# A change to a kernel

A Trainium2 kernel in raw Bass. Each change is traced through the code before it is run; then its result is given, and at the end why.

## The inputs

From the reference program:

~~~python
kernel_name = 'mk_adj_preln_d1_adj_r2_c89a44'
~~~

The reference program's inputs, by name, type and shape:

~~~text
x: float32 [128, 128, 128]
adj: int32 [128, 128, 128]
nodemask: float32 [128, 128]
L0_gnn_W_fwd: float32 [128, 128]
L0_gnn_W_bwd: float32 [128, 128]
L0_gnn_W_loop: float32 [128, 128]
L0_gnn_Wg_fwd: float32 [128, 128]
L0_gnn_Wg_bwd: float32 [128, 128]
L0_gnn_Wg_loop: float32 [128, 128]
L0_gnn_b_fwd: float32 [39, 128]
L0_gnn_b_bwd: float32 [39, 128]
L0_gnn_b_loop: float32 [1, 128]
L0_gnn_bg_fwd: float32 [39, 128]
L0_gnn_bg_bwd: float32 [39, 128]
L0_gnn_bg_loop: float32 [1, 128]
~~~

## The kernel

This version passes the check below. Parts that the changes do not touch are left out, as marked.

~~~python
from contextlib import ExitStack
import numpy as np
import concourse.bass as bass
from concourse import mybir
FP32, FP32R, BF16, INT32 = mybir.dt.float32, mybir.dt.float32r, mybir.dt.bfloat16, mybir.dt.int32
ALU = mybir.AluOpType
ACT = mybir.ActivationFunctionType
AX = mybir.AxisListType
EPS = 1e-5
GROUP = 4
CHUNK = 2
UNROLL = 4
MASKS = 4
REL_BLOCK = 3
def build(nc, x, adj, W_fwd, W_bwd, W_loop, Wg_fwd, Wg_bwd, Wg_loop,
          b_fwd, b_bwd, b_loop, bg_fwd, bg_bwd, bg_loop, out):
    B, N, D = x.shape
    NREL = b_fwd.shape[0]
    assert N == 128 and D == 128 and B % (GROUP * CHUNK) == 0 and NREL % REL_BLOCK == 0
    GROUPS = B // GROUP
    CHUNKS = GROUPS // CHUNK
    GC = GROUP * D
    CG = GROUP * CHUNK
    CC = CG * D
    STORES = CHUNKS - 1 + CHUNK
    STATS, COEF, NORM, HT, PROD, MASK = 6, 4, 3, 2, 1, 1
    FILL_TO = -1
    LOOP_FROM = 4
    LOOP_TO = LOOP_FROM + (GROUPS - STATS - LOOP_FROM) // UNROLL * UNROLL
    assert LOOP_TO > LOOP_FROM
    LOAD_AHEAD = 8
    ctx = ExitStack()
    with ctx:
        def sb(name, shape, dt=FP32):
            return ctx.enter_context(nc.sbuf_tensor(name, shape, dt))
        def sem(name):
            return ctx.enter_context(nc.semaphore(name))
        SIDE = max(B * D, 2 * NREL * D + 36 * D)
        x_all = sb("x_all", [128, SIDE])
        adj_all = sb("adj_all", [128, SIDE], INT32)
        xn = sb("xn", [128, 2, GC])
        hT_hi = sb("hT_hi", [128, 2, GC], FP32R)
        hT_lo = sb("hT_lo", [128, 2, GC], FP32R)
        gate = sb("gate", [128, 2, GC])
        vals = sb("vals", [128, 2, GC])
        mask = sb("mask", [128, MASKS, GROUP * N])
        stats = sb("stats", [128, 2, CG, 6])
        sum_neg = sb("sum_neg", [128, CG])
        diff = sb("diff", [128, CG])
        diff_sq = sb("diff_sq", [128, CG])
        squares = sb("squares", [128, CG])
        var4 = sb("var4", [128, CG])
        mean_neg = sb("mean_neg", [128, 2, CG])
        var_eps = sb("var_eps", [128, 2, CG])
        rstd = sb("rstd", [128, 2, CG])
        shift = sb("shift", [128, 2, CG])
        minus_half = sb("minus_half", [128, CG])
        ident = sb("ident", [128, 128])
        ones = sb("ones", [128, 128])
        w_raw = sb("w_raw", [128, 2, 128])
        w_gT = sb("w_gT", [128, 128])
        w_hi = sb("w_hi", [128, 2 * D], FP32R)
        w_lo = sb("w_lo", [128, 2 * D], FP32R)
        ones_r = sb("ones_r", [128, 128], FP32R)
        bias_rows = sb("bias_rows", [128, 2, 2 * D], FP32R)
        bias_in = sb("bias_in", [2, 2, D])
        bias_hi = sb("bias_hi", [2, 2 * D], FP32R)
        past = sb("past", [2, 1])
        zeros = sb("zeros", [128, 4 * D])
# ... lines 70 to 73 left out
        psum = ctx.enter_context(nc.psum_tensor("psum", [128, 8 * 512], FP32))
        bank = [psum[:, n * 512:n * 512 + 512] for n in range(8)]
        hT_ps, agg_ps = bank[0:2], bank[6:8]
        end_ps = bank[1]
        prod_ps = [psum[:, n * 1024:n * 1024 + 1024].rearrange("p (g a d) -> p g a d", g=GROUP, a=2)
                   for n in (1, 2)]
        x_loaded = [sem(f"x_loaded{n}") for n in range(2)]
        adj_loaded = [sem(f"adj_loaded{n}") for n in range(2)]
        x_first = sem("x_first")
        w_loaded = sem("w_loaded")
        bias_loaded = sem("bias_loaded")
        half_ready = sem("half_ready")
        past_step = sem("past_step")
        ident_step = sem("ident_step")
# ... lines 88 to 91 left out
        bias_hi_ready = sem("bias_hi_ready")
        ones_ready = sem("ones_ready")
        bias_step = sem("bias_step")
        first_step = sem("first_step")
        first_stats = sem("first_stats")
        first_rstd = sem("first_rstd")
        first_coef = sem("first_coef")
        stat_step = sem("stat_step")
        stats_ready = sem("stats_ready")
        rstd_ready = sem("rstd_ready")
        coef_ready = sem("coef_ready")
        normed = sem("normed")
        turned = sem("turned")
# ... lines 105 to 108 left out
        vals_ready = sem("vals_ready")
# ... lines 110 to 122 left out
        TABLE = NREL * D
        room = {"x": 0, "a": 0}
        def view(side, cols):
            base = x_all[:, :] if side == "x" else adj_f32
            at = room[side]
            room[side] += cols
            assert room[side] <= SIDE
            return base[:, at:at + cols]
        DIRS = (("fwd", W_fwd, Wg_fwd), ("bwd", W_bwd, Wg_bwd))
        b_tab = [view("x", TABLE) for _ in DIRS]
        bg_tab = [view("a", TABLE) for _ in DIRS]
        RB = REL_BLOCK * D
# ... lines 135 to 154 left out
        BLOCKS = NREL // REL_BLOCK
        UNITS = 2 * BLOCKS
# ... lines 157 to 179 left out
        def per_graph(ap):
            return ap.rearrange("p (g d) -> p g d", g=GROUP)
        def live(g):
            return not isinstance(g, int) or 0 <= g < GROUPS
        def late(g, slots=2):
            return not isinstance(g, int) or g >= slots
        def steps(eng, step, first, last):
            for t in range(first, LOOP_FROM):
                step(t, t // CHUNK, t % UNROLL)
            with eng.Fori(LOOP_FROM // CHUNK, (LOOP_TO - UNROLL) // CHUNK + 1, UNROLL // CHUNK) as c:
                for j in range(UNROLL):
                    step(c * CHUNK + j, c + j // CHUNK, (LOOP_FROM + j) % UNROLL)
            for t in range(LOOP_TO, last):
                step(t, t // CHUNK, t % UNROLL)
        def filling(t):
            return isinstance(t, int) and t < FILL_TO
        def is_number(g, n):
            return isinstance(g, int) and g == n
        def parts(g):
            if is_number(g, GROUPS - 1):
                return (range(0, GROUP // 2), True), (range(GROUP // 2, GROUP), False)
            return (range(GROUP), False),
        def chunk_after(c, phase, ahead):
            return c + (phase % CHUNK + ahead) // CHUNK
        def arrived(eng, loaded, c, phase):
            p = phase // CHUNK % 2
            eng.wait_ge(loaded[p], (c - p) * 8 + 16)
# ... lines 207 to 209 left out
            def load_tile(to, source, at, col, graphs, loaded):
                sp.dma_start(to[:, bass.ds(col, graphs * D)].rearrange("p (b d) -> p b d", b=graphs),
                             source[bass.ds(at, graphs), :, :].rearrange("b n d -> n b d")
                             ).then_inc(loaded, 16)
            def store_tile(at, col, graphs):
                sp.dma_start(out[bass.ds(at, graphs), :, :].rearrange("b n d -> n b d"),
                             x_all[:, bass.ds(col, graphs * D)].rearrange("p (b d) -> p b d", b=graphs)
                             ).then_inc(stored, 16)
            def places(c):
                if isinstance(c, int):
                    return c * CG, c * CC
                return sp.snap(c * CG), sp.snap(c * CC)
            def load(c, p):
                at, col = places(c)
                sp.wait_ge(x_loaded[p], (c - p) * 8)
                sp.wait_ge(adj_loaded[p], (c - p) * 8)
                load_tile(x_all, x, at, col, CG, x_loaded[p])
                load_tile(adj_all, adj, at, col, CG, adj_loaded[p])
            def store(c):
                at, col = places(c)
                sp.wait_ge(out_ready, c * CHUNK + CHUNK)
                store_tile(at, col, CG)
# ... lines 232 to 275 left out
        def _(pool):
            pool.dma_start(bias_in[:, 0, :], b_loop.to_broadcast([2, D])).then_inc(bias_loaded, 16)
            pool.dma_start(bias_in[:, 1, :], bg_loop.to_broadcast([2, D])).then_inc(bias_loaded, 16)
            pool.memset(minus_half[:, :], -0.5).then_inc(half_ready, 1)
            pool.memset(past[:, :], -1.0).then_inc(past_step, 1)
            pool.memset(ident[:, :], 0.0).then_inc(ident_step, 1)
            pool.wait_ge(past_step, 1)
            pool.affine_select(out=past[:, :], in_=past[:, :], compare_op=ALU.is_ge, fill=0.0,
                               base=-1, pattern=[[-1, 1]], channel_multiplier=1).then_inc(past_step, 1)
            pool.wait_ge(ident_step, 1)
            pool.affine_select(out=ident[:, :], in_=ident[:, :], compare_op=ALU.not_equal, fill=1.0,
                               base=0, pattern=[[-1, 128]], channel_multiplier=1).then_inc(ident_step, 1)
            pool.wait_ge(half_ready, 1)
            def power(p, cols, ready, at, done):
                pool.tensor_tensor(rstd[:, p, cols], var_eps[:, p, cols], minus_half[:, cols], ALU.pow
                                   ).then_inc(ready, 1)
                pool.wait_ge(ready, at)
                pool.tensor_tensor(shift[:, p, cols], mean_neg[:, p, cols], rstd[:, p, cols], ALU.mult
                                   ).then_inc(done, 1)
            def coefficients(c, p):
                pool.wait_ge(stats_ready, c + 1)
                if not isinstance(c, int) or c >= 2:
                    pool.wait_ge(normed, c * CHUNK - CHUNK)
                power(p, slice(GROUP if is_number(c, 0) else 0, CG), rstd_ready, c + 1, coef_ready)
            def edges(g, c, phase):
                if phase % CHUNK == 0:
                    arrived(pool, adj_loaded, c, phase)
                if late(g, MASKS):
                    pool.wait_ge(summed, g - (MASKS - 1))
                pool.tensor_copy(mask[:, phase % MASKS, :], adj_all[:, bass.ds(g * GC, GC)]
                                 ).then_inc(mask_ready, 1)
            def step(t, c, phase):
                if live(t + MASK):
                    edges(t + MASK, chunk_after(c, phase, MASK), (phase + MASK) % UNROLL)
                if phase % CHUNK == 0 and live(t + COEF):
                    coefficients(chunk_after(c, phase, COEF), (phase + COEF) // CHUNK % 2)
            pool.wait_ge(first_stats, 1)
            power(0, slice(0, GROUP), first_rstd, 1, first_coef)
            steps(pool, step, -COEF, GROUPS)
            pool.wait_ge(flag_ready, 1)
            with pool.If(pool.value_load(flag[0:1, 0:1], min_val=0, max_val=1) != 0):
                pool.iota(rel_int[:, :], pattern=[[1, NREL]], base=2, channel_multiplier=0
                          ).then_inc(rel_made, 1)
                with pool.Fori(0, B) as b:
                    pool.wait_ge(g_stat_step, b * 3 + 3)
                    pool.tensor_tensor(g_rstd[:, :], g_var[:, :], minus_half[:, 0:1], ALU.pow
                                       ).then_inc(g_rstd_ready, 1)
        @block.scalar
        def _(act):
            act.preload_act_table(ACT.Sigmoid)
            act.dma_start(w_raw[:, 0, :], W_loop).then_inc(w_loaded, 16)
            act.dma_start(w_raw[:, 1, :], Wg_loop).then_inc(w_loaded, 16)
            def normalise(g, c, phase, graphs):
                s, p = phase % 2, phase // CHUNK % 2
                if graphs[0] == 0:
                    if is_number(g, 0):
                        act.wait_ge(first_coef, 1)
                    elif phase % CHUNK == 0 or is_number(g, 1):
                        act.wait_ge(coef_ready, c + 1)
                    if late(g):
                        act.wait_ge(turned, g - 1)
                for j in graphs:
                    k = phase % CHUNK * GROUP + j
                    last = nc.scalar.activation(
                        xn[:, s, j * D:j * D + D], x_all[:, bass.ds(g * GC + j * D, D)], ACT.Identity,
                        bias=shift[:, p, k:k + 1], scale=rstd[:, p, k:k + 1])
                if graphs[-1] == GROUP - 1:
                    last.then_inc(normed, 1)
            def relu_turned(g, phase):
                s = phase % 2
                act.wait_ge(turned, g + 1)
                if late(g):
                    act.wait_ge(prod_ready, g - 1)
                nc.scalar.activation(hT_hi[:, s, :], hT_ps[s], ACT.Relu).then_inc(hi_ready, 1)
            def sigmoid(g, phase):
                s = phase % 2
                for graphs, more in parts(g):
                    if more:
                        act.wait_ge(half_prod, 1)
                    else:
                        act.wait_ge(prod_ready, g + 1)
                    if late(g):
                        act.wait_ge(vals_ready, g - 1)
                    some = slice(graphs[0], graphs[-1] + 1)
                    nc.scalar.activation(per_graph(gate[:, s, :])[:, some, :], prod_ps[s][:, some, 1, :],
                                         ACT.Sigmoid).then_inc(half_gate if more else gate_ready, 1)
            def watch(c, phase):
                arrived(act, adj_loaded, c, phase)
                nc.scalar.activation(junk[:, phase // CHUNK % 2, :], adj_all[:, bass.ds(c * CC, CC)], ACT.Abs,
                                     bias=minus_half[:, 0:1],
                                     accum_out=dist[:, bass.ds(c, 1)]).then_inc(dist_ready, 1)
            def step(t, c, phase):
                norm = (t + NORM, chunk_after(c, phase, NORM), (phase + NORM) % UNROLL)
                if filling(t):
                    if live(t + NORM):
                        normalise(*norm, range(GROUP))
                    if live(t + HT):
                        relu_turned(t + HT, (phase + HT) % UNROLL)
                    return
                if live(t):
                    sigmoid(t, phase)
                if live(t + NORM):
                    normalise(*norm, range(0, GROUP // 2))
                if live(t + HT):
                    relu_turned(t + HT, (phase + HT) % UNROLL)
                if live(t + NORM):
                    normalise(*norm, range(GROUP // 2, GROUP))
                if (phase + 1) % CHUNK == 0 and live(t + 1):
                    watch(chunk_after(c, phase, 1), (phase + 1) % UNROLL)
            act.wait_ge(bias_loaded, 32)
            nc.scalar.activation(bias_hi[:, :], bias_in[:, :, :].rearrange("p a d -> p (a d)"), ACT.Copy
                                 ).then_inc(bias_hi_ready, 1)
            act.wait_ge(w_turned, 1)
            nc.scalar.activation(w_gT[:, :], bank[6][:, 128:256], ACT.Copy).then_inc(w_gT_ready, 1)
            nc.scalar.activation(w_hi[:, 0:D], bank[6][:, 0:D], ACT.Copy).then_inc(w_hi_ready, 1)
            act.wait_ge(w_turned, 2)
            nc.scalar.activation(w_hi[:, D:2 * D], bank[7][:, 0:D], ACT.Copy).then_inc(w_hi_ready, 1)
            act.wait_ge(half_ready, 1)
            steps(act, step, -NORM, GROUPS)
            act.wait_ge(flag_ready, 1)
            with act.If(act.value_load(flag[0:1, 0:1], min_val=0, max_val=1) != 0):
                with act.Fori(0, B) as b:
                    act.wait_ge(g_turned, b + 1)
                    nc.scalar.activation(g_hT, bank[0][:, 0:D], ACT.Relu)
                    nc.scalar.activation(g_adjT, bank[1][:, 0:N], ACT.Copy).then_inc(g_hT_ready, 1)
                    act.wait_ge(g_prod, b + 1)
                    nc.scalar.activation(g_P, bank[2][:, 0:3 * D], ACT.Copy)
                    nc.scalar.activation(g_G, bank[3][:, 0:3 * D], ACT.Copy).then_inc(g_PG, 1)
                    act.wait_ge(l_in_ready, b + 1)
                    nc.scalar.activation(g_gate[2], g_gatein[2], ACT.Sigmoid).then_inc(l_gate_ready, 1)
                    with act.Fori(0, BLOCKS) as k:
                        for d in range(2):
                            act.wait_ge(g_in_ready, b * UNITS + k * 2 + (d + 1))
                            nc.scalar.activation(g_gate[d], g_gatein[d], ACT.Sigmoid
                                                 ).then_inc(g_gate_ready, 1)
        @block.vector
        def _(dve):
            nc.vector.memset(ones[:, :], 1.0).then_inc(ones_ready, 1)
            nc.vector.memset(zeros[:, :], 0.0).then_inc(bias_step, 1)
            dve.wait_ge(ones_ready, 1)
            nc.vector.tensor_copy(ones_r[:, :], ones[:, :]).then_inc(ones_ready, 1)
            dve.wait_ge(bias_step, 1)
            nc.vector.tensor_copy(bias_rows[:, :, :].rearrange("p a d -> p (a d)"), zeros[:, :]
                                  ).then_inc(bias_step, 1)
            def row_stats(g, c, phase):
                p = phase // CHUNK % 2
                if is_number(g, 0):
                    dve.wait_ge(x_first, 16)
                elif phase % CHUNK == 0 or is_number(g, 1):
                    arrived(dve, x_loaded, c, phase)
                for j in range(GROUP):
                    k = phase % CHUNK * GROUP + j
                    last = nc.vector.bn_stats(stats[:, p, k, :], x_all[:, bass.ds(g * GC + j * D, D)])
                if is_number(g, 0):
                    last.then_inc(first_step, 1)
                elif phase % CHUNK == CHUNK - 1:
                    last.then_inc(stat_step, 1)
            def sums(p, cols, step, at):
                st = stats[:, p, cols, :]
                dve.wait_ge(step, at)
                nc.vector.scalar_tensor_tensor(out=sum_neg[:, cols], in0=st[:, :, 1], scalar=-1.0,
                                               in1=st[:, :, 4], op0=ALU.mult, op1=ALU.subtract)
                nc.vector.tensor_tensor(squares[:, cols], st[:, :, 2], st[:, :, 5], ALU.add)
                nc.vector.tensor_tensor(diff[:, cols], st[:, :, 1], st[:, :, 4], ALU.subtract
                                        ).then_inc(step, 1)
            def mean(p, cols, step, at):
                dve.wait_ge(step, at + 1)
                nc.vector.tensor_tensor(diff_sq[:, cols], diff[:, cols], diff[:, cols], ALU.mult
                                        ).then_inc(step, 1)
                nc.vector.tensor_scalar(mean_neg[:, p, cols], sum_neg[:, cols], 0.5, None, ALU.mult)
            def variance(p, cols, step, at):
                dve.wait_ge(step, at + 2)
                nc.vector.scalar_tensor_tensor(out=var4[:, cols], in0=squares[:, cols], scalar=4.0 / D,
                                               in1=diff_sq[:, cols], op0=ALU.mult, op1=ALU.add
                                               ).then_inc(step, 1)
            def variance_eps(p, cols, step, at, ready):
                dve.wait_ge(step, at + 3)
                nc.vector.tensor_scalar(var_eps[:, p, cols], var4[:, cols], 0.25, EPS, ALU.mult, ALU.add
                                        ).then_inc(ready, 1)
            def messages(g, phase):
                s = phase % 2
                for graphs, more in parts(g):
                    if more:
                        dve.wait_ge(half_gate, 1)
                    else:
                        dve.wait_ge(gate_ready, g + 1)
                    if late(g):
                        dve.wait_ge(summed, g - 1)
                    some = slice(graphs[0], graphs[-1] + 1)
                    nc.vector.tensor_tensor(per_graph(vals[:, s, :])[:, some, :], prod_ps[s][:, some, 0, :],
                                            per_graph(gate[:, s, :])[:, some, :], ALU.mult
                                            ).then_inc(half_vals if more else vals_ready, 1)
            def low_part(g, phase):
                s = phase % 2
                dve.wait_ge(hi_ready, g + 1)
                if late(g):
                    dve.wait_ge(prod_ready, g - 1)
                nc.vector.scalar_tensor_tensor(out=hT_lo[:, s, :], in0=hT_ps[s], scalar=0.0,
                                               in1=hT_hi[:, s, :].bitcast(FP32), op0=ALU.max,
                                               op1=ALU.subtract).then_inc(hT_ready, 1)
            def output(g, phase):
                s = phase % 2
                for graphs, more in parts(g):
                    if more:
                        dve.wait_ge(half_summed, 1)
                    else:
                        dve.wait_ge(summed, g + 1)
                    at, size = graphs[0] * D, len(graphs) * D
                    sums_ps = (end_ps if at else agg_ps[s])[:, at:at + size]
                    cols = x_all[:, bass.ds(g * GC + at, size)]
                    done = nc.vector.scalar_tensor_tensor(out=cols, in0=sums_ps, scalar=0.0, in1=cols,
                                                          op0=ALU.max, op1=ALU.add)
                    if not more:
                        done.then_inc(out_ready, 1)
            def split_bias():
                dve.wait_ge(past_step, 2)
                dve.wait_ge(bias_hi_ready, 1)
                dve.wait_ge(bias_step, 2)
                for n in range(2):
                    nc.vector.scalar_tensor_tensor(
                        out=bias_rows[0:2, n, :], in0=bias_hi[:, :].bitcast(FP32), scalar=past[:, 0:1],
                        in1=bias_in[:, :, :].rearrange("p a d -> p (a d)"), op0=ALU.mult, op1=ALU.add
                    ).then_inc(bias_step, 1)
            def split_weights():
                for n in range(2):
                    dve.wait_ge(w_hi_ready, n + 1)
                    nc.vector.tensor_tensor(w_lo[:, n * D:n * D + D], bank[6 + n][:, 0:D],
                                            w_hi[:, n * D:n * D + D].bitcast(FP32), ALU.subtract
                                            ).then_inc(w_lo_ready, 1)
            def step(t, c, phase):
                g, cg, ph = t + STATS, chunk_after(c, phase, STATS), (phase + STATS) % UNROLL
                p = ph // CHUNK % 2
                chunk_done = live(g) and ph % CHUNK == CHUNK - 1
                of = (p, slice(GROUP if is_number(cg, 0) else 0, CG), stat_step, cg * 4 + 1)
                if filling(t):
                    if live(t + HT):
                        low_part(t + HT, (phase + HT) % UNROLL)
                    row_stats(g, cg, ph)
                    if is_number(g, 0):
                        of = (0, slice(0, GROUP), first_step, 1)
                        sums(*of)
                        mean(*of)
                        variance(*of)
                        variance_eps(*of, first_stats)
                    elif chunk_done:
                        if cg >= 2:
                            dve.wait_ge(coef_ready, cg - 1)
                        sums(*of)
                        mean(*of)
                        variance(*of)
                        variance_eps(*of, stats_ready)
                    if t == -3:
                        split_weights()
                        split_bias()
                    return
                if live(g):
                    row_stats(g, cg, ph)
                if live(t):
                    messages(t, phase)
                if chunk_done:
                    sums(*of)
                if live(t - 1):
                    output(t - 1, (phase - 1) % UNROLL)
                if chunk_done:
                    dve.wait_ge(coef_ready, cg - 1)
                    mean(*of)
                    variance(*of)
                if live(t + HT):
                    low_part(t + HT, (phase + HT) % UNROLL)
                if chunk_done:
                    variance_eps(*of, stats_ready)
            steps(dve, step, -STATS, GROUPS + 1)
            dve.wait_ge(dist_total, 1)
            nc.vector.reduce_sum(dist_sum[:, :], bank[0][0:1, 0:CHUNKS], axis=AX.X).then_inc(flag_step, 1)
            dve.wait_ge(flag_step, 1)
            nc.vector.tensor_scalar(flag[:, :], dist_sum[:, :], 0.5 * B * N * N, None, ALU.is_gt).then_inc(flag_ready, 1)
            dve.wait_ge(flag_ready, 1)
            with dve.If(dve.value_load(flag[0:1, 0:1], min_val=0, max_val=1) != 0):
# ... lines 554 to 567 left out
                def wide(ap, n):
                    return ap.unsqueeze(1).to_broadcast([128, n, D])
                def blocks(ap, n):
                    return ap.rearrange("p (r d) -> p r d", r=n)
                with dve.Fori(0, B) as b:
# ... lines 573 to 614 left out
                    nc.vector.scalar_tensor_tensor(out=g_out, in0=bank[4][:, 0:D], scalar=0.0, in1=g_x,
                                                   op0=ALU.max, op1=ALU.add).then_inc(g_out_ready, 1)
        @block.tensor
        def _(pe):
            def turn_weights(raw_w, raw_g, gT, ready, copied, at):
                nc.tensor.transpose(bank[6][:, 0:128], raw_w, ident[:, :])
                nc.tensor.transpose(bank[6][:, 128:256], raw_g, ident[:, :]).then_inc(ready, 1)
                pe.wait_ge(copied, at)
                nc.tensor.matmul(bank[7][:, 0:128], raw_w, gT, start=True, stop=True).then_inc(ready, 1)
            pe.wait_ge(ident_step, 2)
            pe.wait_ge(w_loaded, 32)
            turn_weights(w_raw[:, 0, :], w_raw[:, 1, :], w_gT[:, :], w_turned, w_gT_ready, 1)
            def turn_rows(g, phase):
                s = phase % 2
                pe.wait_ge(normed, g + 1)
                if late(g):
                    pe.wait_ge(hT_ready, g - 1)
                for j in range(GROUP):
                    last = nc.tensor.transpose(hT_ps[s][:, j * N:j * N + N], xn[:, s, j * D:j * D + D],
                                               ident[:, :])
                last.then_inc(turned, 1)
            def products(g, phase):
                s = phase % 2
                pe.wait_ge(hT_ready, g + 1)
                if late(g):
                    pe.wait_ge(vals_ready, g - 1)
                for q in range(0, GROUP, 2):
                    nc.tensor.matmul(prod_ps[s][:, q:q + 2, :, :], ones_r[:, :], bias_rows[:, :, :],
                                     start=True, stop=False)
                    for j in (q, q + 1):
                        hi, lo = (h[:, s, j * N:j * N + N] for h in (hT_hi, hT_lo))
                        to = prod_ps[s][:, j, :, :]
                        nc.tensor.matmul(to, hi, w_hi[:, :], start=False, stop=False)
                        nc.tensor.matmul(to, hi, w_lo[:, :], start=False, stop=False)
                        last = nc.tensor.matmul(to, lo, w_hi[:, :], start=False, stop=(j == q + 1))
                    if is_number(g, GROUPS - 1) and q == 0:
                        last.then_inc(half_prod, 1)
                last.then_inc(prod_ready, 1)
            def aggregate(g, phase):
                s = phase % 2
                pe.wait_ge(mask_ready, g + 1)
                for graphs, more in parts(g):
                    to = end_ps if graphs[0] else agg_ps[s]
                    if more:
                        pe.wait_ge(half_vals, 1)
                    else:
                        pe.wait_ge(vals_ready, g + 1)
                    if late(g) and not graphs[0]:
                        pe.wait_ge(out_ready, g - 1)
                    for j in graphs:
                        last = nc.tensor.matmul(to[:, j * D:j * D + D],
                                                mask[:, phase % MASKS, j * N:j * N + N],
                                                vals[:, s, j * D:j * D + D], start=True, stop=True)
                    last.then_inc(half_summed if more else summed, 1)
            def step(t, c, phase):
                if live(t + HT):
                    turn_rows(t + HT, (phase + HT) % UNROLL)
                if live(t + PROD):
                    if is_number(t, -PROD):
                        pe.wait_ge(w_lo_ready, 2)
                        pe.wait_ge(ones_ready, 2)
                        pe.wait_ge(bias_step, 4)
                    products(t + PROD, (phase + PROD) % UNROLL)
                if live(t):
                    aggregate(t, phase)
            steps(pe, step, -HT, GROUPS)
            pe.wait_ge(dist_ready, CHUNKS)
            pe.wait_ge(hT_ready, GROUPS)
            nc.tensor.matmul(bank[0][0:1, 0:CHUNKS], ones[:, 0:1], dist[:, :], start=True, stop=True
                             ).then_inc(dist_total, 1)
            pe.wait_ge(flag_ready, 1)
            with pe.If(pe.value_load(flag[0:1, 0:1], min_val=0, max_val=1) != 0):
                pe.wait_ge(tab_loaded, 16 * 10)
                for d in range(2):
                    if d:
                        pe.wait_ge(g_setup, 2)
                    turn_weights(g_wraw[:, 2 * d * D:2 * d * D + D],
                                 g_wraw[:, 2 * d * D + D:2 * d * D + 2 * D],
                                 g_wgT[:, d * D:d * D + D], g_w_turned, g_setup, 2 * d + 1)
                pe.wait_ge(g_setup, 4)
                with pe.Fori(0, B) as b:
                    pe.wait_ge(g_normed, b + 1)
# ... lines 697 to 714 left out
_INS = ["x", "adj", "L0_gnn_W_fwd", "L0_gnn_W_bwd", "L0_gnn_W_loop", "L0_gnn_Wg_fwd", "L0_gnn_Wg_bwd",
        "L0_gnn_Wg_loop", "L0_gnn_b_fwd", "L0_gnn_b_bwd", "L0_gnn_b_loop", "L0_gnn_bg_fwd",
        "L0_gnn_bg_bwd", "L0_gnn_bg_loop"]
def kernel(**inputs):
# ... lines 719 to 722 left out
    for name in _INS:
        a = np.ascontiguousarray(inputs[name])
        arrays[f"in_{name}"] = a
        args.append(nc.dram_tensor(f"in_{name}", a.shape, mybir.dt.from_np(a.dtype), kind="ExternalInput").ap())
    out = nc.dram_tensor("out", arrays["in_x"].shape, FP32, kind="ExternalOutput").ap()
# ... lines 728 to 731 left out
~~~

## The check

Each version is built for the chip and then run in the instruction-level simulator with its race detector on. The run must end, and the outputs must be finite and agree with the reference within bounds. A version can fail by a data race, a semaphore race, a deadlock, NaN or inf, wrong values, a read of memory that it has not written, or a refusal by the build. The simulator fills memory that was never written with NaN and refuses most reads of bytes that still belong to an earlier tile. The race detector takes semaphore waits and drains, with what follows from them, as order. Queue order serves between TensorE's matmuls and transposes, except in the row-tile case below; on another engine it does not order a compute instruction's write after an earlier compute instruction's read, whatever the distance. It also counts as data races, when nothing orders them, two engines on one PSUM bank and 32-partition quadrant, reads included; two matmuls from different row tiles of one tiling mode into one bank and quadrant; and two Pool instructions in which different Q7 cores both read or both write the same 16 partitions, the cores being counted from each operand's start partition. A wait on an engine's compute instruction covers its earlier compute instructions. Most reads of SBUF or PSUM bytes last written under another tensor's name are refused, padding included.

## Change 1, to the kernel above

~~~diff
--- before.py
+++ after.py
@@ -24,7 +24,7 @@
     CC = CG * D
     STORES = CHUNKS - 1 + CHUNK
     STATS, COEF, NORM, HT, PROD, MASK = 6, 4, 3, 2, 1, 1
-    FILL_TO = -1
+    PAIRS = CG // 2
     LOOP_FROM = 4
     LOOP_TO = LOOP_FROM + (GROUPS - STATS - LOOP_FROM) // UNROLL * UNROLL
     assert LOOP_TO > LOOP_FROM
@@ -44,16 +44,10 @@
         gate = sb("gate", [128, 2, GC])
         vals = sb("vals", [128, 2, GC])
         mask = sb("mask", [128, MASKS, GROUP * N])
-        stats = sb("stats", [128, 2, CG, 6])
-        sum_neg = sb("sum_neg", [128, CG])
-        diff = sb("diff", [128, CG])
-        diff_sq = sb("diff_sq", [128, CG])
-        squares = sb("squares", [128, CG])
-        var4 = sb("var4", [128, CG])
+        stats = sb("stats", [128, 2, PAIRS, 6])
         mean_neg = sb("mean_neg", [128, 2, CG])
         var_eps = sb("var_eps", [128, 2, CG])
         rstd = sb("rstd", [128, 2, CG])
-        shift = sb("shift", [128, 2, CG])
         minus_half = sb("minus_half", [128, CG])
         ident = sb("ident", [128, 128])
         ones = sb("ones", [128, 128])
@@ -61,11 +55,7 @@
         w_gT = sb("w_gT", [128, 128])
         w_hi = sb("w_hi", [128, 2 * D], FP32R)
         w_lo = sb("w_lo", [128, 2 * D], FP32R)
-        ones_r = sb("ones_r", [128, 128], FP32R)
-        bias_rows = sb("bias_rows", [128, 2, 2 * D], FP32R)
-        bias_in = sb("bias_in", [2, 2, D])
-        bias_hi = sb("bias_hi", [2, 2 * D], FP32R)
-        past = sb("past", [2, 1])
+        bias_all = sb("bias_all", [128, 2, D])
         zeros = sb("zeros", [128, 4 * D])
         junk = sb("junk", [128, 2, CC], BF16)
         dist = sb("dist", [128, CHUNKS])
@@ -83,22 +73,20 @@
         w_loaded = sem("w_loaded")
         bias_loaded = sem("bias_loaded")
         half_ready = sem("half_ready")
-        past_step = sem("past_step")
         ident_step = sem("ident_step")
         w_turned = sem("w_turned")
         w_gT_ready = sem("w_gT_ready")
         w_hi_ready = sem("w_hi_ready")
         w_lo_ready = sem("w_lo_ready")
-        bias_hi_ready = sem("bias_hi_ready")
+        zeros_ready = sem("zeros_ready")
+        bits_set = sem("bits_set")
+        seeded = sem("seeded")
         ones_ready = sem("ones_ready")
-        bias_step = sem("bias_step")
-        first_step = sem("first_step")
         first_stats = sem("first_stats")
-        first_rstd = sem("first_rstd")
+        first_var = sem("first_var")
         first_coef = sem("first_coef")
-        stat_step = sem("stat_step")
         stats_ready = sem("stats_ready")
-        rstd_ready = sem("rstd_ready")
+        var_ready = sem("var_ready")
         coef_ready = sem("coef_ready")
         normed = sem("normed")
         turned = sem("turned")
@@ -191,8 +179,6 @@
                     step(c * CHUNK + j, c + j // CHUNK, (LOOP_FROM + j) % UNROLL)
             for t in range(LOOP_TO, last):
                 step(t, t // CHUNK, t % UNROLL)
-        def filling(t):
-            return isinstance(t, int) and t < FILL_TO
         def is_number(g, n):
             return isinstance(g, int) and g == n
         def parts(g):
@@ -274,44 +260,55 @@
                 sp.wait_ge(g_stored, 16 * B + 16)
         @block.gpsimd
         def _(pool):
-            pool.dma_start(bias_in[:, 0, :], b_loop.to_broadcast([2, D])).then_inc(bias_loaded, 16)
-            pool.dma_start(bias_in[:, 1, :], bg_loop.to_broadcast([2, D])).then_inc(bias_loaded, 16)
+            pool.memset(ident[:, :], 0.0).then_inc(ident_step, 1)
             pool.memset(minus_half[:, :], -0.5).then_inc(half_ready, 1)
-            pool.memset(past[:, :], -1.0).then_inc(past_step, 1)
-            pool.memset(ident[:, :], 0.0).then_inc(ident_step, 1)
-            pool.wait_ge(past_step, 1)
-            pool.affine_select(out=past[:, :], in_=past[:, :], compare_op=ALU.is_ge, fill=0.0,
-                               base=-1, pattern=[[-1, 1]], channel_multiplier=1).then_inc(past_step, 1)
             pool.wait_ge(ident_step, 1)
             pool.affine_select(out=ident[:, :], in_=ident[:, :], compare_op=ALU.not_equal, fill=1.0,
                                base=0, pattern=[[-1, 128]], channel_multiplier=1).then_inc(ident_step, 1)
             pool.wait_ge(half_ready, 1)
-            def power(p, cols, ready, at, done):
-                pool.tensor_tensor(rstd[:, p, cols], var_eps[:, p, cols], minus_half[:, cols], ALU.pow
-                                   ).then_inc(ready, 1)
-                pool.wait_ge(ready, at)
-                pool.tensor_tensor(shift[:, p, cols], mean_neg[:, p, cols], rstd[:, p, cols], ALU.mult
+            def coefficients(p, lo, hi, var_done, at, done):
+                st = stats[:, p, lo // 2:hi // 2, :].rearrange("p k (e f) -> p k e f", e=2)
+                pool.tensor_scalar(var_eps[:, p, lo:hi].rearrange("p (k e) -> p k e", e=2), st[:, :, :, 2],
+                                   1.0 / D, EPS, ALU.mult, ALU.add).then_inc(var_done, 1)
+                pool.tensor_scalar(mean_neg[:, p, lo:hi].rearrange("p (k e) -> p k e", e=2), st[:, :, :, 1],
+                                   -1.0, 0.0, ALU.mult, ALU.add)
+                pool.wait_ge(var_done, at)
+                pool.tensor_tensor(rstd[:, p, lo:hi], var_eps[:, p, lo:hi], minus_half[:, lo:hi], ALU.pow
                                    ).then_inc(done, 1)
-            def coefficients(c, p):
-                pool.wait_ge(stats_ready, c + 1)
-                if not isinstance(c, int) or c >= 2:
-                    pool.wait_ge(normed, c * CHUNK - CHUNK)
-                power(p, slice(GROUP if is_number(c, 0) else 0, CG), rstd_ready, c + 1, coef_ready)
-            def edges(g, c, phase):
-                if phase % CHUNK == 0:
-                    arrived(pool, adj_loaded, c, phase)
-                if late(g, MASKS):
+            def normalise(g):
+                s, p = g % 2, g // CHUNK % 2
+                if g == 0:
+                    pool.wait_ge(first_coef, 1)
+                elif g % CHUNK == 0 or g == 1:
+                    pool.wait_ge(coef_ready, g // CHUNK + 1)
+                if g >= 2:
+                    pool.wait_ge(turned, g - 1)
+                for j in range(GROUP):
+                    k = g % CHUNK * GROUP + j
+                    last = pool.tensor_scalar(
+                        xn[:, s, j * D:j * D + D], x_all[:, g * GC + j * D:g * GC + j * D + D],
+                        mean_neg[:, p, k:k + 1], rstd[:, p, k:k + 1], ALU.add, ALU.mult)
+                last.then_inc(normed, 1)
+            def edges(g):
+                if g % CHUNK == 0:
+                    arrived(pool, adj_loaded, g // CHUNK, g % UNROLL)
+                if g >= MASKS:
                     pool.wait_ge(summed, g - (MASKS - 1))
-                pool.tensor_copy(mask[:, phase % MASKS, :], adj_all[:, bass.ds(g * GC, GC)]
+                pool.tensor_copy(mask[:, g % MASKS, :], adj_all[:, g * GC:g * GC + GC]
                                  ).then_inc(mask_ready, 1)
-            def step(t, c, phase):
+            pool.wait_ge(first_stats, 1)
+            coefficients(0, 0, GROUP, first_var, 1, first_coef)
+            for t in range(-NORM, GROUPS):
+                if live(t + NORM):
+                    normalise(t + NORM)
+                if t == -NORM or (t % CHUNK == 0 and live(t + COEF)):
+                    c = (t + COEF) // CHUNK
+                    pool.wait_ge(stats_ready, c + 1)
+                    if c >= 2:
+                        pool.wait_ge(normed, c * CHUNK - CHUNK)
+                    coefficients(c % 2, GROUP if c == 0 else 0, CG, var_ready, c + 1, coef_ready)
                 if live(t + MASK):
-                    edges(t + MASK, chunk_after(c, phase, MASK), (phase + MASK) % UNROLL)
-                if phase % CHUNK == 0 and live(t + COEF):
-                    coefficients(chunk_after(c, phase, COEF), (phase + COEF) // CHUNK % 2)
-            pool.wait_ge(first_stats, 1)
-            power(0, slice(0, GROUP), first_rstd, 1, first_coef)
-            steps(pool, step, -COEF, GROUPS)
+                    edges(t + MASK)
             pool.wait_ge(flag_ready, 1)
             with pool.If(pool.value_load(flag[0:1, 0:1], min_val=0, max_val=1) != 0):
                 pool.iota(rel_int[:, :], pattern=[[1, NREL]], base=2, channel_multiplier=0
@@ -325,28 +322,20 @@
             act.preload_act_table(ACT.Sigmoid)
             act.dma_start(w_raw[:, 0, :], W_loop).then_inc(w_loaded, 16)
             act.dma_start(w_raw[:, 1, :], Wg_loop).then_inc(w_loaded, 16)
-            def normalise(g, c, phase, graphs):
-                s, p = phase % 2, phase // CHUNK % 2
-                if graphs[0] == 0:
-                    if is_number(g, 0):
-                        act.wait_ge(first_coef, 1)
-                    elif phase % CHUNK == 0 or is_number(g, 1):
-                        act.wait_ge(coef_ready, c + 1)
-                    if late(g):
-                        act.wait_ge(turned, g - 1)
-                for j in graphs:
-                    k = phase % CHUNK * GROUP + j
-                    last = nc.scalar.activation(
-                        xn[:, s, j * D:j * D + D], x_all[:, bass.ds(g * GC + j * D, D)], ACT.Identity,
-                        bias=shift[:, p, k:k + 1], scale=rstd[:, p, k:k + 1])
-                if graphs[-1] == GROUP - 1:
-                    last.then_inc(normed, 1)
             def relu_turned(g, phase):
                 s = phase % 2
                 act.wait_ge(turned, g + 1)
                 if late(g):
                     act.wait_ge(prod_ready, g - 1)
                 nc.scalar.activation(hT_hi[:, s, :], hT_ps[s], ACT.Relu).then_inc(hi_ready, 1)
+            def seed(g, phase):
+                s = phase % 2
+                if late(g):
+                    act.wait_ge(vals_ready, g - 1)
+                nc.scalar.activation(
+                    prod_ps[s].rearrange("p g a d -> p g (a d)"),
+                    bias_all[:, :, :].rearrange("p a d -> p (a d)").unsqueeze(1)
+                    .to_broadcast([128, GROUP, 2 * D]), ACT.Copy).then_inc(seeded, 1)
             def sigmoid(g, phase):
                 s = phase % 2
                 for graphs, more in parts(g):
@@ -365,33 +354,27 @@
                                      bias=minus_half[:, 0:1],
                                      accum_out=dist[:, bass.ds(c, 1)]).then_inc(dist_ready, 1)
             def step(t, c, phase):
-                norm = (t + NORM, chunk_after(c, phase, NORM), (phase + NORM) % UNROLL)
-                if filling(t):
-                    if live(t + NORM):
-                        normalise(*norm, range(GROUP))
-                    if live(t + HT):
-                        relu_turned(t + HT, (phase + HT) % UNROLL)
-                    return
-                if live(t):
-                    sigmoid(t, phase)
-                if live(t + NORM):
-                    normalise(*norm, range(0, GROUP // 2))
                 if live(t + HT):
                     relu_turned(t + HT, (phase + HT) % UNROLL)
-                if live(t + NORM):
-                    normalise(*norm, range(GROUP // 2, GROUP))
+                if live(t) and live(t + 2):
+                    seed(t + 2, (phase + 2) % UNROLL)
+                if live(t + PROD):
+                    sigmoid(t + PROD, (phase + PROD) % UNROLL)
                 if (phase + 1) % CHUNK == 0 and live(t + 1):
                     watch(chunk_after(c, phase, 1), (phase + 1) % UNROLL)
-            act.wait_ge(bias_loaded, 32)
-            nc.scalar.activation(bias_hi[:, :], bias_in[:, :, :].rearrange("p a d -> p (a d)"), ACT.Copy
-                                 ).then_inc(bias_hi_ready, 1)
+            act.dma_start(bias_all[:, 0, :], b_loop.to_broadcast([128, D])).then_inc(bias_loaded, 16)
+            act.dma_start(bias_all[:, 1, :], bg_loop.to_broadcast([128, D])).then_inc(bias_loaded, 16)
             act.wait_ge(w_turned, 1)
             nc.scalar.activation(w_gT[:, :], bank[6][:, 128:256], ACT.Copy).then_inc(w_gT_ready, 1)
             nc.scalar.activation(w_hi[:, 0:D], bank[6][:, 0:D], ACT.Copy).then_inc(w_hi_ready, 1)
             act.wait_ge(w_turned, 2)
             nc.scalar.activation(w_hi[:, D:2 * D], bank[7][:, 0:D], ACT.Copy).then_inc(w_hi_ready, 1)
+            act.wait_ge(bias_loaded, 32)
+            act.wait_ge(bits_set, 1)
+            seed(0, 0)
+            seed(1, 1)
             act.wait_ge(half_ready, 1)
-            steps(act, step, -NORM, GROUPS)
+            steps(act, step, -HT, GROUPS)
             act.wait_ge(flag_ready, 1)
             with act.If(act.value_load(flag[0:1, 0:1], min_val=0, max_val=1) != 0):
                 with act.Fori(0, B) as b:
@@ -410,48 +393,25 @@
                                                  ).then_inc(g_gate_ready, 1)
         @block.vector
         def _(dve):
+            nc.vector.memset(zeros[:, :], 0.0).then_inc(zeros_ready, 1)
             nc.vector.memset(ones[:, :], 1.0).then_inc(ones_ready, 1)
-            nc.vector.memset(zeros[:, :], 0.0).then_inc(bias_step, 1)
-            dve.wait_ge(ones_ready, 1)
-            nc.vector.tensor_copy(ones_r[:, :], ones[:, :]).then_inc(ones_ready, 1)
-            dve.wait_ge(bias_step, 1)
-            nc.vector.tensor_copy(bias_rows[:, :, :].rearrange("p a d -> p (a d)"), zeros[:, :]
-                                  ).then_inc(bias_step, 1)
             def row_stats(g, c, phase):
                 p = phase // CHUNK % 2
                 if is_number(g, 0):
                     dve.wait_ge(x_first, 16)
                 elif phase % CHUNK == 0 or is_number(g, 1):
                     arrived(dve, x_loaded, c, phase)
-                for j in range(GROUP):
-                    k = phase % CHUNK * GROUP + j
-                    last = nc.vector.bn_stats(stats[:, p, k, :], x_all[:, bass.ds(g * GC + j * D, D)])
+                if phase % CHUNK == 0 and late(g, 2 * CHUNK):
+                    dve.wait_ge(coef_ready, c - 1)
+                for j in range(0, GROUP, 2):
+                    k = (phase % CHUNK * GROUP + j) // 2
+                    last = nc.vector.bn_stats(
+                        stats[:, p, k, :],
+                        x_all[:, bass.ds(g * GC + j * D, 2 * D)].rearrange("p (b d) -> p d b", b=2))
                 if is_number(g, 0):
-                    last.then_inc(first_step, 1)
+                    last.then_inc(first_stats, 1)
                 elif phase % CHUNK == CHUNK - 1:
-                    last.then_inc(stat_step, 1)
-            def sums(p, cols, step, at):
-                st = stats[:, p, cols, :]
-                dve.wait_ge(step, at)
-                nc.vector.scalar_tensor_tensor(out=sum_neg[:, cols], in0=st[:, :, 1], scalar=-1.0,
-                                               in1=st[:, :, 4], op0=ALU.mult, op1=ALU.subtract)
-                nc.vector.tensor_tensor(squares[:, cols], st[:, :, 2], st[:, :, 5], ALU.add)
-                nc.vector.tensor_tensor(diff[:, cols], st[:, :, 1], st[:, :, 4], ALU.subtract
-                                        ).then_inc(step, 1)
-            def mean(p, cols, step, at):
-                dve.wait_ge(step, at + 1)
-                nc.vector.tensor_tensor(diff_sq[:, cols], diff[:, cols], diff[:, cols], ALU.mult
-                                        ).then_inc(step, 1)
-                nc.vector.tensor_scalar(mean_neg[:, p, cols], sum_neg[:, cols], 0.5, None, ALU.mult)
-            def variance(p, cols, step, at):
-                dve.wait_ge(step, at + 2)
-                nc.vector.scalar_tensor_tensor(out=var4[:, cols], in0=squares[:, cols], scalar=4.0 / D,
-                                               in1=diff_sq[:, cols], op0=ALU.mult, op1=ALU.add
-                                               ).then_inc(step, 1)
-            def variance_eps(p, cols, step, at, ready):
-                dve.wait_ge(step, at + 3)
-                nc.vector.tensor_scalar(var_eps[:, p, cols], var4[:, cols], 0.25, EPS, ALU.mult, ALU.add
-                                        ).then_inc(ready, 1)
+                    last.then_inc(stats_ready, 1)
             def messages(g, phase):
                 s = phase % 2
                 for graphs, more in parts(g):
@@ -487,15 +447,6 @@
                                                           op0=ALU.max, op1=ALU.add)
                     if not more:
                         done.then_inc(out_ready, 1)
-            def split_bias():
-                dve.wait_ge(past_step, 2)
-                dve.wait_ge(bias_hi_ready, 1)
-                dve.wait_ge(bias_step, 2)
-                for n in range(2):
-                    nc.vector.scalar_tensor_tensor(
-                        out=bias_rows[0:2, n, :], in0=bias_hi[:, :].bitcast(FP32), scalar=past[:, 0:1],
-                        in1=bias_in[:, :, :].rearrange("p a d -> p (a d)"), op0=ALU.mult, op1=ALU.add
-                    ).then_inc(bias_step, 1)
             def split_weights():
                 for n in range(2):
                     dve.wait_ge(w_hi_ready, n + 1)
@@ -503,47 +454,16 @@
                                             w_hi[:, n * D:n * D + D].bitcast(FP32), ALU.subtract
                                             ).then_inc(w_lo_ready, 1)
             def step(t, c, phase):
-                g, cg, ph = t + STATS, chunk_after(c, phase, STATS), (phase + STATS) % UNROLL
-                p = ph // CHUNK % 2
-                chunk_done = live(g) and ph % CHUNK == CHUNK - 1
-                of = (p, slice(GROUP if is_number(cg, 0) else 0, CG), stat_step, cg * 4 + 1)
-                if filling(t):
-                    if live(t + HT):
-                        low_part(t + HT, (phase + HT) % UNROLL)
-                    row_stats(g, cg, ph)
-                    if is_number(g, 0):
-                        of = (0, slice(0, GROUP), first_step, 1)
-                        sums(*of)
-                        mean(*of)
-                        variance(*of)
-                        variance_eps(*of, first_stats)
-                    elif chunk_done:
-                        if cg >= 2:
-                            dve.wait_ge(coef_ready, cg - 1)
-                        sums(*of)
-                        mean(*of)
-                        variance(*of)
-                        variance_eps(*of, stats_ready)
-                    if t == -3:
-                        split_weights()
-                        split_bias()
-                    return
-                if live(g):
-                    row_stats(g, cg, ph)
+                if is_number(t, -3):
+                    split_weights()
                 if live(t):
                     messages(t, phase)
-                if chunk_done:
-                    sums(*of)
                 if live(t - 1):
                     output(t - 1, (phase - 1) % UNROLL)
-                if chunk_done:
-                    dve.wait_ge(coef_ready, cg - 1)
-                    mean(*of)
-                    variance(*of)
                 if live(t + HT):
                     low_part(t + HT, (phase + HT) % UNROLL)
-                if chunk_done:
-                    variance_eps(*of, stats_ready)
+                if live(t + STATS):
+                    row_stats(t + STATS, chunk_after(c, phase, STATS), (phase + STATS) % UNROLL)
             steps(dve, step, -STATS, GROUPS + 1)
             dve.wait_ge(dist_total, 1)
             nc.vector.reduce_sum(dist_sum[:, :], bank[0][0:1, 0:CHUNKS], axis=AX.X).then_inc(flag_step, 1)
@@ -621,6 +541,10 @@
                 nc.tensor.transpose(bank[6][:, 128:256], raw_g, ident[:, :]).then_inc(ready, 1)
                 pe.wait_ge(copied, at)
                 nc.tensor.matmul(bank[7][:, 0:128], raw_w, gT, start=True, stop=True).then_inc(ready, 1)
+            pe.wait_ge(zeros_ready, 1)
+            for n in range(2, 6):
+                last = nc.tensor.matmul(bank[n], zeros[:, 0:128], zeros[:, :], start=True, stop=True)
+            last.then_inc(bits_set, 1)
             pe.wait_ge(ident_step, 2)
             pe.wait_ge(w_loaded, 32)
             turn_weights(w_raw[:, 0, :], w_raw[:, 1, :], w_gT[:, :], w_turned, w_gT_ready, 1)
@@ -636,18 +560,14 @@
             def products(g, phase):
                 s = phase % 2
                 pe.wait_ge(hT_ready, g + 1)
-                if late(g):
-                    pe.wait_ge(vals_ready, g - 1)
-                for q in range(0, GROUP, 2):
-                    nc.tensor.matmul(prod_ps[s][:, q:q + 2, :, :], ones_r[:, :], bias_rows[:, :, :],
-                                     start=True, stop=False)
-                    for j in (q, q + 1):
-                        hi, lo = (h[:, s, j * N:j * N + N] for h in (hT_hi, hT_lo))
-                        to = prod_ps[s][:, j, :, :]
-                        nc.tensor.matmul(to, hi, w_hi[:, :], start=False, stop=False)
-                        nc.tensor.matmul(to, hi, w_lo[:, :], start=False, stop=False)
-                        last = nc.tensor.matmul(to, lo, w_hi[:, :], start=False, stop=(j == q + 1))
-                    if is_number(g, GROUPS - 1) and q == 0:
+                pe.wait_ge(seeded, g + 1)
+                for j in range(GROUP):
+                    hi, lo = (h[:, s, j * N:j * N + N] for h in (hT_hi, hT_lo))
+                    to = prod_ps[s][:, j, :, :]
+                    nc.tensor.matmul(to, hi, w_hi[:, :], start=False, stop=False, skip_group_check=True)
+                    nc.tensor.matmul(to, hi, w_lo[:, :], start=False, stop=False, skip_group_check=True)
+                    last = nc.tensor.matmul(to, lo, w_hi[:, :], start=False, stop=True, skip_group_check=True)
+                    if is_number(g, GROUPS - 1) and j == GROUP // 2 - 1:
                         last.then_inc(half_prod, 1)
                 last.then_inc(prod_ready, 1)
             def aggregate(g, phase):
@@ -672,13 +592,12 @@
                 if live(t + PROD):
                     if is_number(t, -PROD):
                         pe.wait_ge(w_lo_ready, 2)
-                        pe.wait_ge(ones_ready, 2)
-                        pe.wait_ge(bias_step, 4)
                     products(t + PROD, (phase + PROD) % UNROLL)
                 if live(t):
                     aggregate(t, phase)
             steps(pe, step, -HT, GROUPS)
             pe.wait_ge(dist_ready, CHUNKS)
+            pe.wait_ge(ones_ready, 1)
             pe.wait_ge(hT_ready, GROUPS)
             nc.tensor.matmul(bank[0][0:1, 0:CHUNKS], ones[:, 0:1], dist[:, :], start=True, stop=True
                              ).then_inc(dist_total, 1)
~~~

### Trace

1. Hunks in order.
- `FILL_TO` goes, `PAIRS = 4` comes.
- `stats` becomes [128,2,4,6]. `sum_neg`, `diff`, `diff_sq`, `squares`, `var4`, `shift`, `ones_r`, `bias_rows`, `bias_in`, `bias_hi`, `past` go; `bias_all` [128,2,D] comes.
- Semaphores: `zeros_ready`, `bits_set`, `seeded`, `first_var`, `var_ready` come.
- `filling` goes.
- Pool: new `coefficients`, `normalise`, `edges` in a Python loop.
- ACT: `normalise` removed, `seed` added, sigmoid one step earlier, bias DMAs moved here.
- DVE: paired `bn_stats`, arithmetic chains and bias split removed, order changed.
- PE: zero matmuls into banks 2 to 5; `products` accumulates on the seed; `ones_ready` wait moved to the end.

2. Does the paired `bn_stats` give the right numbers? Its input is `(b d) -> p d b`, shape [128,128,2], 256 elements. Even positions are graph j, odd ones graph j+1. The old code combined entries 1 and 4 as two means and 2 and 5 as two sums of squares with factor 1/D in total, so the six numbers are count, mean and squares for even and odd elements. Each half now has D elements, so variance is entry 2 over D, as `1.0 / D, EPS, ALU.mult, ALU.add` computes. Entry 1 negated is `mean_neg`. The view `(e f)` with e=2 puts entries 1, 4 and 2, 5 where they are read, and `(k e)` restores graph order. `(x + mean_neg) * rstd` matches the old scale and shift. Whether the builder takes a three-dimensional input here is unstated; the output is one six-element row.

3. `stats` slots. `coefficients(0, 0, 4)` reads pairs 0 and 1 after `first_stats`; `coefficients(0, 4, 8)` reads pairs 2 and 3 after `stats_ready` 1, raised at g=1. At g=4 (c=2, slot 0) DVE waits `coef_ready` 1. That increment is on the `pow`, later in Pool's queue than both stats readers, and a wait covers earlier instructions. At g=6 it waits for 2. The slot is free.

4. Coefficient slots on Pool. The `pow` waits `var_done`, `first_var` 1 then `var_ready` c+1. Chunk c writes `mean_neg`, `var_eps`, `rstd` in slot c%2 after `normed >= 2c-2`, so groups 2c-4 and 2c-3 are finished. c=0 second half writes disjoint columns; c=1 uses the fresh slot. `normalise(1)` waits `coef_ready` 1, even groups above 0 wait c+1, and the mean instruction precedes that increment. All operands start at partition 0, so each core keeps its own partitions.

5. Reads of `x_all` by Pool. Group 0 follows `first_stats`, after `x_first` 16; later groups follow `coef_ready`, after `stats_ready`, after DVE's `arrived`. DVE's in-place `output(g)` follows `summed`, hence products, `turned`, `normed`. `xn` is rewritten only after `turned >= g-1`. Closed in both directions.

6. Are the seed's written bits reliable? PE runs `matmul(bank[n], zeros[:, 0:128], zeros[:, :], start=True...)` for n=2..5: 128 output partitions and 512 columns each, so every bit of those banks is set. `zeros_ready` 1 orders the memset. No printed start=True touches banks 2 to 5 before the flag: transposes use 0 and 1, weights 6 and 7, aggregation 6, 7 and end_ps bank 1. The Trainium skill's PSUM page says ScalarE writes leave the bits alone and a matmul without the first flag adds to engine-written data where the bit is set. Its warning about non-zero seeds concerns a cleared bit, which no longer occurs here. Each product adds three terms to the bias, with start=False throughout.

7. Is the seed operand legal and the right value? `bias_all` [128, 256] broadcast to [128,4,256], written fp32 into [128,4,256]: 4 KiB across two banks, by ScalarE, 4-byte dtype. Product partitions are nodes, columns (a d), so one bias row repeated on every partition is correct. The two DMAs share `bias_loaded`, but the wait is for 32, their total. Both columns are written in full.

8. Seed ordering. `seed(0)`, `seed(1)` follow `bits_set` 1, on the last zero matmul. At t=0, `seed(2)` waits `vals_ready` 1: messages(0) has read banks 2 and 3, and it waited for `gate_ready` 1, so ACT's own earlier sigmoid read is finished too. PE products(0) precede that. In the loop, `seed(t+2)` waits `vals_ready` t+1. PE works on the other pair of banks meanwhile. `products(g)` waits `seeded >= g+1`, which carries the removed `vals_ready` wait. At t=GROUPS-3 the last seed is for GROUPS-1; total GROUPS seeds. No bank conflict appears.

9. The last group: `half_prod` is on j=1, end of bank 4; ACT then reads bank 4 while PE writes bank 5. This holds since two graphs of 256 columns fill a bank.

10. Deadlock at the start. DVE t=-6..-3 does stats 0 to 3, `split_weights` before stats 3; that needs ACT's prologue and PE's `turn_weights`. Pool: normalise(0), coefficients(0) half two, normalise(1), chunk 1, normalise(2) on `turned` 1, edges(0). PE turns 0 and 1. ACT t=-2 relu(0), t=-1 relu(1), sigmoid(0). DVE t=-2 low_part(0), stats(4) on `coef_ready` 1; t=-1 low_part(1), stats(5). Pool t=0 then finds `stats_ready` 3. ACT t=0: relu(2) needs PE turn(2), normed 3, given at Pool t=-1. No cycle.

11. Middle trip, t even. Pool needs `turned` t+2 (PE step t-1, from normed t+2, Pool step t-1) and stats of group t+5 (DVE step t-1). That DVE step needs messages(t-1), output(t-2) and low_part(t+1), none of which need Pool step t. `edges(t+1)` needs summed t-2. ACT seed(t+2) needs messages(t), whose gate came in ACT step t-1. Progress holds. At the tail Pool's edges(GROUPS-1) is at t=GROUPS-2, ACT's sigmoid(GROUPS-1) likewise.

12. Removed waits on PE: `ones_ready` 2 and `bias_step` 4 served removed buffers. `w_lo_ready` 2 still covers `w_hi`. `ones` now gets `ones_ready` 1 before the distance matmul. ACT's `watch` still follows `half_ready`.

13. The fallback branch is partly left out. The printed `tab_loaded` of 16*10 fits four tables, four weights and two more loads; nothing printed there names a removed buffer. Space falls slightly.

14. Weighing: the riskiest new access is accumulation on a ScalarE-written seed, closed by the four full-bank zero matmuls and `pe.wait_ge(seeded, g + 1)`. What remains is builder acceptance of the paired `bn_stats` and the unseen branch. No fault follows from the printed lines, so a pass is forecast.

Verdict before the run: it passes the check (chance of passing: 80 in 100).

### Result

The version passed the check.

## Why change 1 passed

A near version deadlocked:

~~~text
DeadlockException: Deadlock detected!
simulate(): machine quiescent with 5 timeline(s) still parked — deadlock:
  Core 0: PL waits for an instruction of its own.
  The program has branches, so an instruction said to be still to come may never run.
  Core 0: PL is stuck at I-262 (EventSemaphore, just before kernel.py:288): coef_ready (Sem122) is 1 and must be >= 2. PL I-271 (TensorTensor, kernel.py:276) would add 1, but comes 7 instructions after this wait, on the same engine; 14 more instructions would add to it.
[cut]
~~~

From that version to this one:

~~~diff
--- before.py
+++ after.py
@@ -302,5 +302,5 @@
                 if live(t + NORM):
                     normalise(t + NORM)
-                if t % CHUNK == 1 and live(t + COEF):
+                if t == -NORM or (t % CHUNK == 0 and live(t + COEF)):
                     c = (t + COEF) // CHUNK
                     pool.wait_ge(stats_ready, c + 1)
~~~

The Pool stream is now a plain Python loop in which `normalise` both waits on `coef_ready` and shares an in-order queue with its only producer, `coefficients`. Step t begins with `normalise(t + NORM)`. For even g above 0 this waits for g // CHUNK + 1, so chunk c, from 1 on, must be computed in an earlier step than 2c - 3.

The guard `t == -NORM or (t % CHUNK == 0 and live(t + COEF))` does that. It gives chunk 0 at t = -3, chunk 1 at t = -2 and chunk 2 at t = 0. `normalise(2)` comes at t = -1 and `normalise(4)` at t = 1.

The near version used `t % CHUNK == 1`. Chunk 0 still fell at t = -3, but chunk 1 fell at t = -1, after `normalise(2)` in the same step. That call waits for `coef_ready` 2 with only 1 given. The message says exactly this: Pool stuck with `coef_ready` at 1, needing 2, while I-271, a TensorTensor that would add 1, comes 7 instructions later on the same engine.

The deciding rule comes from the code and the message: a wait cannot be met by an increment behind it on its own queue. Running the chunk earlier needs its statistics in time. `stats_ready` 2 comes from group 3 at DVE t = -3, which needs nothing from Pool beyond the identity set up in its prologue.

On a chip. No chip run of this version is shown, and a pass in the simulator leaves that open.

The trace in hindsight. The forecast was right. Step 10 decided the start: it places "chunk 1" before "normalise(2)", the order that the near version broke. Step 11 follows the middle trip but never states that chunk (t + 4) // 2 precedes `normalise(t + 4)` at step t + 1.

Step 11 is false in "from normed t+2, Pool step t-1": `normalise(t + 1)` raises `normed` to t + 2, and it runs in Pool step t - 2.

Step 13's account of `16 * 10` rested partly on left-out lines. The pass settles step 2's doubt whether the builder takes the paired `bn_stats` input, and step 14's doubt about it.

To carry over. When a consumer is moved onto the in-order queue of its own producer, list both by step number for the first chunks and check that each producing call is issued before the wait that needs it.
